# Start-up schedule of the block pipeline: first expert chunks of block 0 issued ahead of its turn, and the low-part split of w2 moved on GpSimd

A Trainium2 kernel in raw Bass, reviewed for correctness before it was run.

## The reference

~~~python
import numpy as np
import jax
import jax.numpy as jnp
def _softmax(x, axis=-1):
    return jax.nn.softmax(x, axis=axis)
def _gelu(x):
    return jax.nn.gelu(x, approximate=True)
def _silu(x):
    return jax.nn.silu(x)
def _sigmoid(x):
    return jax.nn.sigmoid(x)
def _layernorm(x, axis=-1, eps=1e-05):
    m = jnp.mean(x, axis=axis, keepdims=True)
    v = jnp.var(x, axis=axis, keepdims=True)
    return (x - m) / jnp.sqrt(v + eps)
def _scatter_add(tgt, idx, src, axis=0):
    return tgt.at[idx].add(src)
def _segment_sum(src, seg, n):
    return jax.ops.segment_sum(src, seg, n)
kernel_name = 'mk_adj_ffn_d1_adj_r2_36823b'
def setup_inputs(seed: int=0):
    np.random.seed(seed)
    _w = jnp.asarray
    def _rec_inputs():
        import jax
        import jax.numpy as jnp
        _gk = jax.random.key(seed)
        x = -0.0002928 + 1 * jax.random.normal(jax.random.fold_in(_gk, 1), (128, 64, 128), jnp.float32)
        _a = jax.random.bernoulli(jax.random.fold_in(_gk, 2), 0.125, (64, 64))
        _a = jnp.logical_or(_a, jnp.swapaxes(_a, -1, -2))
        _a = jnp.logical_or(_a, jnp.eye(64, dtype=bool))
        adj = _a.astype(jnp.int32)
        return (x, adj)
    x, adj = _rec_inputs()
    def _L0_gnn_setup():
        import jax, jax.numpy as jnp
        import numpy as np
        ALPHA = 0.2
        NEG_INF = -1000000000000.0
        key = jax.random.key(seed)
        k1, k2, k3, k4, k5 = jax.random.split(key, 5)
        B, N, C_in, C_out = (8, 1024, 128, 128)
        inp = jax.random.normal(k1, (B, N, C_in), dtype=jnp.float32)
        adj = jax.random.randint(k2, (N, N), 0, 2, dtype=jnp.int32)
        limit = 1.414 * np.sqrt(6.0 / (C_in + C_out))
        W1 = jax.random.uniform(k3, (C_in, C_out), jnp.float32, -limit, limit)
        W2 = jax.random.uniform(k4, (C_in, C_out), jnp.float32, -limit, limit)
        W3 = jax.random.uniform(k5, (C_in, C_out), jnp.float32, -limit, limit)
        return {'inp': inp, 'adj': adj, 'W1': W1, 'W2': W2, 'W3': W3}
    _L0_gnn_all = _L0_gnn_setup()
    _L0_gnn_in = {k: v for k, v in _L0_gnn_all.items() if k in ('W1', 'W2', 'W3')}
    del _L0_gnn_all
    def _L0_ffn_setup():
        import jax, jax.numpy as jnp
        import numpy as np
        N_EXPERTS = 8
        TOP_K = 2
        key = jax.random.key(seed)
        ks = jax.random.split(key, 5)
        B, T, C, E, H = (8, 1024, 128, 8, 341)
        scale = 1.0 / np.sqrt(C)
        return {'x': jax.random.normal(ks[0], (B, T, C), dtype=jnp.float32), 'router_w': jax.random.normal(ks[1], (E, C), dtype=jnp.float32) * scale, 'w1': jax.random.normal(ks[2], (E, H, C), dtype=jnp.float32) * scale, 'w2': jax.random.normal(ks[3], (E, C, H), dtype=jnp.float32) * (1.0 / np.sqrt(H)), 'w3': jax.random.normal(ks[4], (E, H, C), dtype=jnp.float32) * scale}
    _L0_ffn_all = _L0_ffn_setup()
    _L0_ffn_in = {k: v for k, v in _L0_ffn_all.items() if k in ('router_w', 'w1', 'w2', 'w3')}
    del _L0_ffn_all
    return {'x': x, 'adj': adj, 'L0_gnn_W1': _L0_gnn_in['W1'], 'L0_gnn_W2': _L0_gnn_in['W2'], 'L0_gnn_W3': _L0_gnn_in['W3'], 'L0_ffn_router_w': _L0_ffn_in['router_w'], 'L0_ffn_w1': _L0_ffn_in['w1'], 'L0_ffn_w2': _L0_ffn_in['w2'], 'L0_ffn_w3': _L0_ffn_in['w3']}
def reference(x, adj, L0_gnn_W1, L0_gnn_W2, L0_gnn_W3, L0_ffn_router_w, L0_ffn_w1, L0_ffn_w2, L0_ffn_w3):
    import jax
    import jax.numpy as jnp
    def _L0_gnn_ref(inp, adj, W1, W2, W3):
        import jax, jax.numpy as jnp
        import numpy as np
        ALPHA = 0.2
        NEG_INF = -1000000000000.0
        h1 = jnp.einsum('bnc,cd->bnd', inp, W1)
        h2 = jnp.einsum('bnc,cd->bnd', inp, W2)
        h3 = jnp.einsum('bnc,cd->bnd', inp, W3)
        e = jnp.einsum('bnd,bmd->bnm', h1, h2)
        e = jax.nn.leaky_relu(e, ALPHA)
        e = jnp.where(adj[None, :, :] > 0, e, NEG_INF)
        attention = jax.nn.softmax(e, axis=-1)
        h_prime = jnp.einsum('bnm,bmd->bnd', attention, h3)
        return jax.nn.relu(h_prime)
    def _L0_ffn_ref(x, router_w, w1, w2, w3):
        import jax, jax.numpy as jnp
        import numpy as np
        N_EXPERTS = 8
        TOP_K = 2
        B, T, C = x.shape
        flat = x.reshape(-1, C)
        logits = flat @ router_w.T
        probs = jax.nn.softmax(logits, axis=-1)
        topk_probs, topk_idx = jax.lax.top_k(probs, TOP_K)
        topk_probs = topk_probs / (jnp.sum(topk_probs, axis=-1, keepdims=True) + 1e-09)
        onehot = jax.nn.one_hot(topk_idx, N_EXPERTS, dtype=flat.dtype)
        gates = jnp.einsum('nk,nke->ne', topk_probs, onehot)
        h1 = jnp.einsum('nc,ehc->neh', flat, w1)
        h3 = jnp.einsum('nc,ehc->neh', flat, w3)
        h = jax.nn.silu(h1) * h3
        y = jnp.einsum('neh,ech->nec', h, w2)
        out = jnp.einsum('ne,nec->nc', gates, y)
        return out.reshape(B, T, C)
    x = x + _L0_gnn_ref(_layernorm(x, axis=-1), adj, L0_gnn_W1, L0_gnn_W2, L0_gnn_W3)
    x = x + _L0_ffn_ref(_layernorm(x, axis=-1), L0_ffn_router_w, L0_ffn_w1, L0_ffn_w2, L0_ffn_w3)
    return x
_drawn_inputs = setup_inputs
def setup_inputs(seed=0):
    import zlib
    import numpy as np
    out = dict(_drawn_inputs(seed))
    spreads = {}
    factors = {}
    for name, (base, spread) in spreads.items():
        noise = np.random.default_rng([zlib.crc32(name.encode()), seed]).standard_normal(out[name].shape)
        drawn = base * np.exp(spread * noise) if base else spread * noise
        out[name] = jnp.asarray(drawn.astype(out[name].dtype))
    for name, factor in factors.items():
        out[name] = (out[name] * factor).astype(out[name].dtype)
    return out
~~~

## The kernel before

This version passed the check below.

~~~python
from contextlib import ExitStack
import concourse.bass as bass
from concourse import mybir
BATCH, N, C = 128, 64, 128
E, H = 8, 341
P = 128
T = BATCH * N
BT = 512
NB = T // BT
TI = BT // P
FULL = H // P
REST = H - FULL * P
PURE = E * FULL
MIXED = -(-E * REST // P)
CH = PURE + MIXED
LAG = 4
ALPHA, NEG, EPS, TOP_EPS = 0.2, 1e12, 1e-5, 1e-9
TINY = 2.0 ** -126
SEGMENTS = []
for _k in range(MIXED):
    _p = 0
    while _p < P:
        _e = min((_k * P + _p) // REST, E - 1)
        _end = P if _e == E - 1 else min(P, (_e + 1) * REST - _k * P)
        SEGMENTS.append((_k, _p, _end, _e))
        _p = _end
SOON = 2
LATE_DMAS = 1 + len(SEGMENTS)
IDLE = range(29, 34)
HEAD = 18
def kernel_body(nc, x, adj, gnn_w1T, gnn_w2T, gnn_w3, routerT, w1T, w3T, w2, outT):
    fp32, fp32r, i32 = mybir.dt.float32, mybir.dt.float32r, mybir.dt.int32
    ALU, ACT, X = mybir.AluOpType, mybir.ActivationFunctionType, mybir.AxisListType.X
    PE, DVE, SCA, POOL, SP = nc.tensor, nc.vector, nc.scalar, nc.gpsimd, nc.sync
    x_blocks = x.rearrange("(b t p) c -> p b t c", t=TI, p=P)
    gate_rows = [nc.dram_tensor(f"gate_rows{i}", (E, BT), fp32).ap() for i in range(2)]
    with ExitStack() as ctx:
        def sb(name, shape, dt=fp32):
            return ctx.enter_context(nc.sbuf_tensor(name, shape, dt))
        def pair(name, shape, dt=fp32, n=2):
            return [sb(f"{name}{i}", shape, dt) for i in range(n)]
        def bank(name):
            return ctx.enter_context(nc.psum_tensor(name, [P, BT], fp32))
        def sem(name):
            return ctx.enter_context(nc.semaphore(name))
        ident = sb("ident", [P, P])
        adj_sb = sb("adj_sb", [P, N], i32)
        mask = sb("mask", [P, TI, N])
        no_edge = sb("no_edge", [P, TI, N])
        tie = sb("tie", [P, TI, E, E])
        minus_half, eps = sb("minus_half", [P, TI]), sb("eps", [P, TI])
        g1T, g2T, g3 = sb("g1T", [P, C]), sb("g2T", [P, C]), sb("g3", [P, C])
        scores_w = sb("scores_w", [P, C])
        rw = sb("rw", [P, P])
        rw_hi, rw_lo = sb("rw_hi", [P, P], fp32r), sb("rw_lo", [P, P], fp32r)
        w1_hi, w1_lo = sb("w1_hi", [P, CH, P], fp32r), sb("w1_lo", [P, CH, P], fp32r)
        w3_hi, w3_lo = sb("w3_hi", [P, CH, P], fp32r), sb("w3_lo", [P, CH, P], fp32r)
        w2_hi, w2_lo = sb("w2_hi", [P, CH, P], fp32r), sb("w2_lo", [P, CH, P], fp32r)
        gate = pair("gate", [P, E + MIXED, BT])
        w1_in = gate[1][:, 0:6, :].rearrange("p a b -> p (a b)")[:, 0:CH * P].rearrange("p (c k) -> p c k", k=P)
        w3_in = gate[1][:, 6:12, :].rearrange("p a b -> p (a b)")[:, 0:CH * P].rearrange("p (c k) -> p c k", k=P)
        w2_in = gate[0][:, E:E + 6, :].rearrange("p a b -> p (a b)")[:, 0:CH * P].rearrange("p (c k) -> p c k", k=P)
        x_in = pair("x_in", [P, TI, C])
        stats = sb("stats", [P, TI, 6])
        apart, squares = sb("apart", [P, TI]), sb("squares", [P, TI])
        mean, var_eps, rstd = sb("mean", [P, TI]), sb("var_eps", [P, TI]), sb("rstd", [P, TI])
        xn = sb("xn", [P, TI, C])
        xnT = sb("xnT", [P, BT])
        qT = sb("qT", [P, BT])
        v = sb("v", [P, TI, C])
        small_e = sb("small_e", [P, TI, N])
        scores = sb("scores", [P, TI, N])
        row_max = sb("row_max", [P, TI])
        probs = sb("probs", [P, TI, P])
        row_sum = sb("row_sum", [P, TI])
        row_scale = sb("row_scale", [P, TI])
        probsT = sb("probsT", [P, TI, P])
        att = sb("att", [P, TI, C])
        x2 = pair("x2", [P, TI, C])
        mean2, var_eps2, rstd2 = sb("mean2", [P, TI]), sb("var_eps2", [P, TI]), sb("rstd2", [P, TI])
        xn2 = sb("xn2", [P, TI, C])
        xT_hi, xT_lo = pair("xT_hi", [P, BT], fp32r), pair("xT_lo", [P, BT], fp32r)
        logitsT = sb("logitsT", [P, BT])
        logits = sb("logits", [P, TI, E])
        top = sb("top", [P, TI])
        shifted = sb("shifted", [P, TI, E])
        expo = sb("expo", [P, TI, E])
        total = sb("total", [P, TI])
        prob = sb("prob", [P, TI, E])
        above = sb("above", [P, TI, E, E])
        rank = sb("rank", [P, TI, E])
        gates = sb("gates", [P, TI, E])
        gatesT = sb("gatesT", [TI * E, P])
        act = pair("act", [P, BT])
        gated = pair("gated", [P, BT])
        hid = pair("hid", [P, BT], n=4)
        hid_hi, hid_lo = pair("hid_hi", [P, BT], fp32r, 4), pair("hid_lo", [P, BT], fp32r, 4)
        y_out = sb("y_out", [P, BT])
        h1_ps, h3_ps = [bank("h1_ps0"), bank("h1_ps1")], [bank("h3_ps0"), bank("h3_ps1")]
        y_ps = bank("y_ps")
        A, B, D = bank("att_ps0"), bank("att_ps1"), bank("router_ps")
        gnn_in, adj_in, x_arrived = sem("gnn_in"), sem("adj_in"), sem("x_arrived")
        w1_arrived, w3_arrived, w2_arrived = sem("w1_arrived"), sem("w3_arrived"), sem("w2_arrived")
        pool_step, ident_set, consts_set, masks_set = (sem(n) for n in ("pool_step", "ident_set", "consts_set", "masks_set"))
        wprod_ps, wprod_set, edges_set = sem("wprod_ps"), sem("wprod_set"), sem("edges_set")
        hi_split, lo_split_dve, lo_split_pool = sem("hi_split"), sem("lo_split_dve"), sem("lo_split_pool")
        att_step = sem("att_step")
        moments_set, rstd_set, xn_set, xT_ps, xT_set = (sem(n) for n in ("moments_set", "rstd_set", "xn_set", "xT_ps", "xT_set"))
        q_ps, q_set, v_ps, v_set, e_ps = (sem(n) for n in ("q_ps", "q_set", "v_ps", "v_set", "e_ps"))
        small_set, leaky_set, kept_set, masked_set, shifted_set = (sem(n) for n in ("small_set", "leaky_set", "kept_set", "masked_set", "shifted_set"))
        probs_set, scale_set, pT_ps, pT_set, pv_ps = (sem(n) for n in ("probs_set", "scale_set", "pT_ps", "pT_set", "pv_ps"))
        att_set, x2_set = sem("att_set"), sem("x2_set")
        router_step = sem("router_step")
        moments2_set, rstd2_set, xn2_set, x2T_ps, xhi_set = (sem(n) for n in ("moments2_set", "rstd2_set", "xn2_set", "x2T_ps", "xhi_set"))
        xlo_set, lgT_ps, lgT_set, lg_ps, lg_shifted = (sem(n) for n in ("xlo_set", "lgT_ps", "lgT_set", "lg_ps", "lg_shifted"))
        lg_exp, gates_set, gT_ps, gT_set = (sem(n) for n in ("lg_exp", "gates_set", "gT_ps", "gT_set"))
        rows_written, gate_soon, gate_late = sem("rows_written"), sem("gate_soon"), sem("gate_late")
        h1_done, h3_done, act_set, gated_set = (sem(n) for n in ("h1_done", "h3_done", "act_set", "gated_set"))
        hid_set, hhi_set, hlo_set, w2_done = (sem(n) for n in ("hid_set", "hhi_set", "hlo_set", "w2_done"))
        y_set, out_stored = sem("y_set"), sem("out_stored")
        graphs = [slice(0, N), slice(N, P)]
        def own_scores(at):
            return B[at, :].rearrange("p (t m) -> p t m", t=TI)[:, :, at]
        block = ctx.enter_context(nc.Block())
        def wait(eng, s, count):
            if not isinstance(count, int) or count > 0:
                eng.wait_ge(s, count)
        def over_blocks(eng, start, prepare, multiply, finish=None):
            def turn(b, par, chunks=True, next_block=True, block_after=True):
                for c in range(CH):
                    if chunks:
                        multiply(b, par, c)
                    if next_block:
                        prepare(b + 1, 1 - par, CH + c)
                    if block_after:
                        prepare(b + 2, par, c)
                    if chunks and finish:
                        finish(b, par, c)
            start()
            steps = [k for k in range(2 * CH) if k not in IDLE]
            for i, k in enumerate(steps):
                prepare(0, 0, k)
                if 0 <= i - HEAD < CH:
                    prepare(1, 1, i - HEAD)
            for k in range(len(steps) - HEAD, CH):
                prepare(1, 1, k)
            turn(0, 0)
            with eng.Fori(0, (NB - 4) // 2) as i:
                turn(i * 2 + 1, 1)
                turn(i * 2 + 2, 0)
            turn(NB - 3, 1)
            turn(NB - 2, 0, block_after=False)
            turn(NB - 1, 1, next_block=False, block_after=False)
        @block.sync
        def _(sp):
            def load_x(n, par):
                wait(sp, moments_set, n)
                sp.dma_start(x_in[par][:], x_blocks[:, n] if isinstance(n, int) else
                             x_blocks[:, bass.ds(n, 1)].rearrange("p b t c -> p (b t) c")).then_inc(x_arrived, 16)
            def load_gates(n, par):
                sp.wait_ge(gT_set, n + 1)
                sp.dma_start(gate_rows[par].rearrange("e (t p) -> t e p", t=TI), gatesT[:]).then_inc(rows_written, 16)
                sp.wait_ge(rows_written, n * 16 + 16)
                if isinstance(n, int) and n == 0:
                    sp.wait_ge(lo_split_dve, 3)
                    sp.wait_ge(lo_split_pool, 1)
                for e0, e1, signal in ((0, SOON, gate_soon), (SOON, E, gate_late)):
                    sp.dma_start(gate[par][:, e0:e1, :].rearrange("p e t -> p (e t)"),
                                 gate_rows[par][e0:e1].rearrange("e t -> (e t)").partition_broadcast(P)).then_inc(signal, 16)
                for k, p0, p1, e in SEGMENTS:
                    sp.dma_start(gate[par][p0:p1, E + k, :],
                                 gate_rows[par][e].partition_broadcast(p1 - p0)).then_inc(gate_late, 16)
            def store_out(n):
                sp.wait_ge(y_set, n + 1)
                sp.dma_start(outT[:, bass.ds(n * BT, BT)], y_out[:]).then_inc(out_stored, 16)
            def start():
                load_x(0, 0)
                sp.dma_start(g1T[:], gnn_w1T).then_inc(gnn_in, 16)
                sp.dma_start(g2T[:], gnn_w2T).then_inc(gnn_in, 16)
                sp.dma_start(g3[:], gnn_w3).then_inc(gnn_in, 16)
                sp.dma_start(rw[:], routerT).then_inc(gnn_in, 16)
                sp.dma_start(adj_sb[0:N, :], adj).then_inc(adj_in, 16)
                sp.dma_start(adj_sb[N:P, :], adj).then_inc(adj_in, 16)
                sp.dma_start(w1_in, w1T.rearrange("c (k h) -> c k h", h=P)).then_inc(w1_arrived, 16)
                sp.dma_start(w3_in, w3T.rearrange("c (k h) -> c k h", h=P)).then_inc(w3_arrived, 16)
                sp.dma_start(w2_in, w2.rearrange("(k h) c -> h k c", h=P)).then_inc(w2_arrived, 16)
                load_x(1, 1)
                load_x(2, 0)
                load_gates(0, 0)
            def turn(b, par, load=True, gates=True):
                if load:
                    load_x(b + 3, 1 - par)
                if not isinstance(b, int) or b > 0:
                    store_out(b - 1)
                if gates:
                    load_gates(b + 1, 1 - par)
            start()
            turn(0, 0)
            with sp.Fori(0, (NB - 4) // 2) as i:
                turn(i * 2 + 1, 1)
                turn(i * 2 + 2, 0)
            turn(NB - 3, 1, load=False)
            turn(NB - 2, 0, load=False)
            turn(NB - 1, 1, load=False, gates=False)
            store_out(NB - 1)
            sp.wait_ge(out_stored, NB * 16)
        @block.tensor
        def _(pe):
            def split_product(out, hi_w, lo_w, hi_x, lo_x, start=True, stop=True):
                PE.matmul(out, hi_w, hi_x, start=start, stop=False, skip_group_check=True)
                PE.matmul(out, hi_w, lo_x, start=False, stop=False, skip_group_check=True)
                return PE.matmul(out, lo_w, hi_x, start=False, stop=stop, skip_group_check=True)
            def prepare(n, par, k):
                if k == 5:
                    pe.wait_ge(xn_set, n + 1)
                    wait(pe, pT_set, n)
                    for t in range(TI):
                        last = PE.transpose(A[:, t * P:(t + 1) * P], xn[:, t, :], ident[:])
                    last.then_inc(xT_ps, 1)
                if k == 7:
                    pe.wait_ge(xT_set, n + 1)
                    wait(pe, att_set, n)
                    PE.matmul(B[:], scores_w[:], xnT[:], start=True, stop=True).then_inc(q_ps, 1)
                if k == 8:
                    for t in range(TI):
                        last = PE.matmul(A[:, t * P:(t + 1) * P], xnT[:, t * P:(t + 1) * P], g3[:],
                                         start=True, stop=True, skip_group_check=True)
                    last.then_inc(v_ps, 1)
                if k == 9:
                    pe.wait_ge(q_set, n + 1)
                    for t in range(TI):
                        at = slice(t * P, (t + 1) * P)
                        last = PE.matmul(B[:, at], qT[:, at], xnT[:, at], start=True, stop=True,
                                         skip_group_check=True)
                    last.then_inc(e_ps, 1)
                if k == 14:
                    pe.wait_ge(probs_set, n + 1)
                    pe.wait_ge(v_set, n + 1)
                    for t in range(TI):
                        last = PE.transpose(A[:, t * P:(t + 1) * P], probs[:, t, :], ident[:])
                    last.then_inc(pT_ps, 1)
                if k == 15:
                    pe.wait_ge(pT_set, n + 1)
                    for t in range(TI):
                        last = PE.matmul(B[:, t * P:(t + 1) * P], probsT[:, t, :], v[:, t, :],
                                         start=True, stop=True, skip_group_check=True)
                    last.then_inc(pv_ps, 1)
                if k == 23:
                    pe.wait_ge(xn2_set, n + 1)
                    wait(pe, gT_set, n)
                    for t in range(TI):
                        last = PE.transpose(D[:, t * P:(t + 1) * P], xn2[:, t, :], ident[:])
                    last.then_inc(x2T_ps, 1)
                if k == 25:
                    pe.wait_ge(xlo_set, n + 1)
                    if isinstance(n, int) and n == 0:
                        pe.wait_ge(lo_split_dve, 1)
                    split_product(D[:], rw_hi[:], rw_lo[:], xT_hi[par][:], xT_lo[par][:]).then_inc(lgT_ps, 1)
                if k == 27:
                    pe.wait_ge(lgT_set, n + 1)
                    for t in range(TI):
                        last = PE.transpose(D[:, t * P:(t + 1) * P], logitsT[:, t * P:(t + 1) * P], ident[:])
                    last.then_inc(lg_ps, 1)
                if k == 39:
                    pe.wait_ge(gates_set, n + 1)
                    PE.transpose(D[0:TI * E, 0:P], gates[:].rearrange("p t e -> p (t e)"),
                                 ident[:]).then_inc(gT_ps, 1)
            def start():
                pe.wait_ge(gnn_in, 64)
                PE.matmul(B[:, 0:C], g1T[:], g2T[:], start=True, stop=True).then_inc(wprod_ps, 1)
                pe.wait_ge(ident_set, 1)
                pe.wait_ge(wprod_set, 1)
            def multiply(b, par, c):
                g, i = b * CH + c, par * CH + c
                if c == 0:
                    pe.wait_ge(xlo_set, b + 1)
                    if isinstance(b, int) and b == 0:
                        pe.wait_ge(lo_split_dve, 3)
                wait(pe, act_set, g - 1)
                split_product(h1_ps[i % 2][:], w1_hi[:, c, :], w1_lo[:, c, :],
                              xT_hi[par][:], xT_lo[par][:]).then_inc(h1_done, 1)
                wait(pe, gated_set, g - 1)
                split_product(h3_ps[i % 2][:], w3_hi[:, c, :], w3_lo[:, c, :],
                              xT_hi[par][:], xT_lo[par][:]).then_inc(h3_done, 1)
                if c >= LAG:
                    pe.wait_ge(hlo_set, g - LAG + 1)
                    if c == LAG:
                        if isinstance(b, int) and b == 0:
                            pe.wait_ge(lo_split_pool, 1)
                        wait(pe, y_set, b)
                    split_product(y_ps[:], w2_hi[:, c - LAG, :], w2_lo[:, c - LAG, :],
                                  hid_hi[(i - LAG) % 4][:], hid_lo[(i - LAG) % 4][:],
                                  start=(c == LAG), stop=False).then_inc(w2_done, 1)
                    if c == LAG:
                        for t in range(TI):
                            PE.matmul(y_ps[:, t * P:(t + 1) * P], x2[par][:, t, :], ident[:],
                                      start=False, stop=False, skip_group_check=True)
                elif not isinstance(b, int) or b > 0:
                    tail_product(b, par, c)
            def tail_product(b, par, c):
                g, i = b * CH + c - LAG, (par * CH + c - LAG) % 4
                k = CH - LAG + c
                pe.wait_ge(hlo_set, g + 1)
                split_product(y_ps[:], w2_hi[:, k, :], w2_lo[:, k, :], hid_hi[i][:], hid_lo[i][:],
                              start=False, stop=(k == CH - 1)).then_inc(w2_done, 1)
            over_blocks(pe, start, prepare, multiply)
            for c in range(LAG):
                tail_product(NB, 0, c)
        @block.scalar
        def _(sc):
            def prepare(n, par, k):
                if k == 5:
                    sc.wait_ge(xT_ps, n + 1)
                    SCA.activation(xnT[:], A[:], ACT.Copy).then_inc(xT_set, 1)
                if k == 7:
                    sc.wait_ge(q_ps, n + 1)
                    SCA.activation(qT[:], B[:], ACT.Copy).then_inc(q_set, 1)
                if k == 9:
                    sc.wait_ge(e_ps, n + 1)
                    for at in graphs:
                        last = SCA.activation(small_e[at, :, :], own_scores(at), ACT.Copy, scale=ALPHA)
                    last.then_inc(small_set, 1)
                if k == 10:
                    sc.wait_ge(v_ps, n + 1)
                    SCA.activation(v[:].rearrange("p t c -> p (t c)"), A[:], ACT.Copy).then_inc(v_set, 1)
                if k == 12:
                    sc.wait_ge(shifted_set, n + 1)
                    for at in graphs:
                        last = SCA.activation(probs[at, :, at], scores[at, :, :], ACT.Exp)
                    last.then_inc(probs_set, 1)
                if k == 14:
                    sc.wait_ge(pT_ps, n + 1)
                    SCA.activation(probsT[:].rearrange("p t m -> p (t m)"), A[:], ACT.Copy).then_inc(pT_set, 1)
                if k == 16:
                    sc.wait_ge(pv_ps, n + 1)
                    sc.wait_ge(scale_set, n + 1)
                    for t in range(TI):
                        last = SCA.activation(att[:, t, :], B[:, t * P:(t + 1) * P], ACT.Relu,
                                              scale=row_scale[:, t:t + 1])
                    last.then_inc(att_set, 1)
                if k == 23:
                    sc.wait_ge(x2T_ps, n + 1)
                    wait(sc, h3_done, (n - 1) * CH)
                    SCA.activation(xT_hi[par][:], D[:], ACT.Copy).then_inc(xhi_set, 1)
                if k == 25:
                    sc.wait_ge(lgT_ps, n + 1)
                    SCA.activation(logitsT[:], D[:], ACT.Copy).then_inc(lgT_set, 1)
                if k == 34:
                    sc.wait_ge(lg_shifted, n + 1)
                    SCA.activation(expo[:].rearrange("p t e -> p (t e)"),
                                   shifted[:].rearrange("p t e -> p (t e)"), ACT.Exp).then_inc(lg_exp, 1)
                if k == 40:
                    sc.wait_ge(gT_ps, n + 1)
                    wait(sc, rows_written, n * 16)
                    SCA.activation(gatesT[:], D[0:TI * E, 0:P], ACT.Copy).then_inc(gT_set, 1)
                if isinstance(n, int) and n == 0 and k in WEIGHTS_AT:
                    w_in, hi, arrived = WEIGHTS_AT[k]
                    sc.wait_ge(arrived, 16)
                    SCA.activation(hi[:], w_in, ACT.Copy).then_inc(hi_split, 1)
            EXPONENTIALS_AT = 12
            WEIGHTS_AT = {7: (w1_in, w1_hi, w1_arrived), 14: (w3_in, w3_hi, w3_arrived),
                          16: (w2_in, w2_hi, w2_arrived)}
            def coarse(g, i):
                sc.wait_ge(hid_set, g + 1)
                wait(sc, w2_done, g - 3)
                SCA.activation(hid_hi[i % 4][:], hid[i % 4][:], ACT.Copy).then_inc(hhi_set, 1)
            def start():
                sc.wait_ge(wprod_ps, 1)
                SCA.activation(scores_w[:], B[:, 0:C], ACT.Copy).then_inc(wprod_set, 1)
                SCA.activation(rw_hi[:], rw[:], ACT.Copy).then_inc(hi_split, 1)
            def multiply(b, par, c):
                g, i = b * CH + c, par * CH + c
                if c == LAG and (not isinstance(b, int) or b > 0):
                    result(b - 1)
                sc.wait_ge(h1_done, g + 1)
                wait(sc, hid_set, g - 1)
                SCA.activation(act[i % 2][:], h1_ps[i % 2][:], ACT.Silu).then_inc(act_set, 1)
                if c != EXPONENTIALS_AT and (not isinstance(g, int) or g > 0):
                    coarse(g - 1, i - 1)
            def finish(b, par, c):
                if c == EXPONENTIALS_AT:
                    coarse(b * CH + c - 1, par * CH + c - 1)
            def result(n):
                sc.wait_ge(w2_done, n * CH + CH)
                wait(sc, out_stored, n * 16)
                SCA.activation(y_out[:], y_ps[:], ACT.Copy).then_inc(y_set, 1)
            over_blocks(sc, start, prepare, multiply, finish)
            coarse(NB * CH - 1, 2 * CH - 1)
            result(NB - 1)
        @block.vector
        def _(dve):
            ATT_STEPS, ROUTER_STEPS = 6, 16
            def att(instruction, n, j):
                instruction.then_inc(att_step, 1)
                dve.wait_ge(att_step, n * ATT_STEPS + j)
            def router(instruction, n, j):
                instruction.then_inc(router_step, 1)
                dve.wait_ge(router_step, n * ROUTER_STEPS + j)
            def even_odd(source):
                for t in range(TI):
                    last = DVE.bn_stats(stats[:, t, :], source[:, t, :])
                return last
            def moments(mean, var_eps, step, n):
                DVE.tensor_tensor(mean[:], stats[:, :, 1], stats[:, :, 4], ALU.add)
                DVE.tensor_tensor(apart[:], stats[:, :, 1], stats[:, :, 4], ALU.subtract)
                step(DVE.tensor_tensor(squares[:], stats[:, :, 2], stats[:, :, 5], ALU.add), n, 2)
                DVE.tensor_scalar(mean[:], mean[:], 0.5, None, ALU.mult)
                step(DVE.tensor_tensor(apart[:], apart[:], apart[:], ALU.mult), n, 3)
                step(DVE.scalar_tensor_tensor(squares[:], apart[:], C / 4, squares[:], ALU.mult, ALU.add), n, 4)
                return DVE.tensor_scalar(var_eps[:], squares[:], 1 / C, EPS, ALU.mult, ALU.add)
            def normalise(out, source, mean, rstd, tiles):
                for t in tiles:
                    last = DVE.tensor_scalar(out[:, t, :], source[:, t, :], mean[:, t:t + 1],
                                             rstd[:, t:t + 1], ALU.subtract, ALU.mult)
                return last
            def per_token(a, m):
                return a[:].unsqueeze(2).broadcast_to([P, TI, m])
            def prepare(n, par, k):
                if k == 1:
                    dve.wait_ge(x_arrived, n * 16 + 16)
                    even_odd(x_in[par]).then_inc(att_step, 1)
                if k == 2:
                    dve.wait_ge(att_step, n * ATT_STEPS + 1)
                    moments(mean, var_eps, att, n).then_inc(moments_set, 1)
                if k == 3:
                    dve.wait_ge(rstd_set, n + 1)
                    wait(dve, xT_ps, n)
                    normalise(xn, x_in[par], mean, rstd, (0, 1))
                if k == 4:
                    normalise(xn, x_in[par], mean, rstd, (2, 3)).then_inc(xn_set, 1)
                    if isinstance(n, int) and n == 0:
                        constants()
                if k == 9:
                    dve.wait_ge(small_set, n + 1)
                    for at in graphs:
                        last = DVE.tensor_tensor(scores[at, :, :], own_scores(at), small_e[at, :, :], ALU.max)
                    last.then_inc(leaky_set, 1)
                if k == 11:
                    dve.wait_ge(masked_set, n + 1)
                    att(DVE.reduce_max(row_max[:], scores[:], axis=X), n, 5)
                    DVE.tensor_tensor(scores[:], scores[:], per_token(row_max, N), ALU.subtract).then_inc(shifted_set, 1)
                if k == 13:
                    dve.wait_ge(probs_set, n + 1)
                    att(DVE.reduce_sum(row_sum[:], probs[:], axis=X), n, 6)
                    DVE.reciprocal(row_scale[:], row_sum[:]).then_inc(scale_set, 1)
                if k == 18:
                    dve.wait_ge(x2_set, n + 1)
                    even_odd(x2[par]).then_inc(router_step, 1)
                if k == 19:
                    dve.wait_ge(router_step, n * ROUTER_STEPS + 1)
                    moments(mean2, var_eps2, router, n).then_inc(moments2_set, 1)
                if k == 20:
                    dve.wait_ge(rstd2_set, n + 1)
                    wait(dve, x2T_ps, n)
                    normalise(xn2, x2[par], mean2, rstd2, (0, 1))
                if k == 21:
                    normalise(xn2, x2[par], mean2, rstd2, (2, 3)).then_inc(xn2_set, 1)
                if k == 23:
                    dve.wait_ge(xhi_set, n + 1)
                    DVE.tensor_tensor(xT_lo[par][:], D[:], xT_hi[par][:].bitcast(fp32),
                                      ALU.subtract).then_inc(xlo_set, 1)
                if k == 28:
                    dve.wait_ge(lg_ps, n + 1)
                    router(DVE.tensor_copy(logits[:], D[:].rearrange("p (t e) -> p t e", t=TI)[:, :, 0:E]), n, 5)
                    router(DVE.reduce_max(top[:], logits[:], axis=X), n, 6)
                    DVE.tensor_tensor(shifted[:], logits[:], per_token(top, E), ALU.subtract).then_inc(lg_shifted, 1)
                if k == 35:
                    dve.wait_ge(lg_exp, n + 1)
                    router(DVE.reduce_sum(total[:], expo[:], axis=X), n, 7)
                    router(DVE.reciprocal(top[:], total[:]), n, 8)
                    router(DVE.tensor_tensor(prob[:], expo[:], per_token(top, E), ALU.mult), n, 9)
                this = prob[:].unsqueeze(3).broadcast_to([P, TI, E, E])
                other = prob[:].unsqueeze(2).broadcast_to([P, TI, E, E])
                if k == 36:
                    router(DVE.tensor_tensor(above[:], other, this, ALU.subtract), n, 10)
                    DVE.tensor_tensor(above[:], above[:], tie[:], ALU.is_gt).then_inc(router_step, 1)
                if k == 37:
                    dve.wait_ge(router_step, n * ROUTER_STEPS + 11)
                    router(DVE.reduce_sum(rank[:], above[:], axis=X), n, 12)
                    router(DVE.scalar_tensor_tensor(gates[:], rank[:], 1.5, prob[:], ALU.is_lt, ALU.mult), n, 13)
                if k == 38:
                    router(DVE.reduce_sum(total[:], gates[:], axis=X), n, 14)
                    router(DVE.tensor_scalar_add(total[:], total[:], TOP_EPS), n, 15)
                    router(DVE.reciprocal(top[:], total[:]), n, 16)
                    DVE.tensor_tensor(gates[:], gates[:], per_token(top, E), ALU.mult).then_inc(gates_set, 1)
                if isinstance(n, int) and n == 0 and k in (11, 15):
                    w_in, hi, lo, count = {11: (w1_in, w1_hi, w1_lo, 2), 15: (w3_in, w3_hi, w3_lo, 3)}[k]
                    dve.wait_ge(hi_split, count)
                    DVE.tensor_tensor(lo[:], w_in, hi[:].bitcast(fp32), ALU.subtract).then_inc(lo_split_dve, 1)
            def fine(g, i):
                dve.wait_ge(hhi_set, g + 1)
                DVE.tensor_tensor(hid_lo[i % 4][:], hid[i % 4][:], hid_hi[i % 4][:].bitcast(fp32),
                                  ALU.subtract).then_inc(hlo_set, 1)
            def start():
                pass
            def constants():
                dve.wait_ge(adj_in, 32)
                DVE.tensor_scalar(mask[:], adj_sb[:].unsqueeze(1).broadcast_to([P, TI, N]), 0.0, None,
                                  ALU.is_gt).then_inc(edges_set, 1)
                dve.wait_ge(edges_set, 1)
                DVE.tensor_scalar(no_edge[:], mask[:], -1.0, NEG, ALU.add, ALU.mult)
                DVE.memset(probs[:], 0.0).then_inc(masks_set, 1)
                dve.wait_ge(hi_split, 1)
                DVE.tensor_tensor(rw_lo[:], rw[:], rw_hi[:].bitcast(fp32), ALU.subtract).then_inc(lo_split_dve, 1)
                dve.wait_ge(consts_set, 1)
            def multiply(b, par, c):
                g, i = b * CH + c, par * CH + c
                weight = c // FULL if c < PURE else E + c - PURE
                if c == 0:
                    dve.wait_ge(gate_soon, b * 16 + 16)
                if c == SOON * FULL:
                    dve.wait_ge(gate_late, (b + 1) * (16 * LATE_DMAS))
                dve.wait_ge(h3_done, g + 1)
                wait(dve, hid_set, g - 1)
                DVE.tensor_tensor(gated[i % 2][:], h3_ps[i % 2][:], gate[par][:, weight, :],
                                  ALU.mult).then_inc(gated_set, 1)
                if not isinstance(g, int) or g > 1:
                    fine(g - 2, i - 2)
            over_blocks(dve, start, prepare, multiply)
            for k in (2, 1):
                fine(NB * CH - k, 2 * CH - k)
        @block.gpsimd
        def _(pool):
            def prepare(n, par, k):
                if k == 2:
                    pool.wait_ge(moments_set, n + 1)
                    POOL.tensor_tensor(rstd[:], var_eps[:], minus_half[:], ALU.pow).then_inc(rstd_set, 1)
                if k == 10:
                    if isinstance(n, int) and n == 0:
                        pool.wait_ge(masks_set, 1)
                    pool.wait_ge(leaky_set, n + 1)
                    POOL.tensor_tensor(scores[:], scores[:], mask[:], ALU.mult).then_inc(kept_set, 1)
                    pool.wait_ge(kept_set, n + 1)
                    POOL.tensor_tensor(scores[:], scores[:], no_edge[:], ALU.add).then_inc(masked_set, 1)
                if k == 17:
                    pool.wait_ge(att_set, n + 1)
                    wait(pool, w2_done, (n - 2) * CH + 2 if not isinstance(n, int) or n >= 2 else 0)
                    POOL.tensor_tensor(x2[par][:], x_in[par][:], att[:], ALU.add).then_inc(x2_set, 1)
                if k == 19:
                    pool.wait_ge(moments2_set, n + 1)
                    POOL.tensor_tensor(rstd2[:], var_eps2[:], minus_half[:], ALU.pow).then_inc(rstd2_set, 1)
                if isinstance(n, int) and n == 0 and k == 19:
                    pool.wait_ge(hi_split, 4)
                    POOL.tensor_tensor(w2_lo[:], w2_in, w2_hi[:].bitcast(fp32), ALU.subtract).then_inc(lo_split_pool, 1)
            def start():
                POOL.memset(ident[:], 0.0).then_inc(pool_step, 1)
                pool.wait_ge(pool_step, 1)
                POOL.affine_select(out=ident[:], in_=ident[:], compare_op=ALU.not_equal, fill=1.0, base=0,
                                   pattern=[[-1, P]], channel_multiplier=1).then_inc(ident_set, 1)
                POOL.memset(tie[:], -TINY).then_inc(pool_step, 1)
                pool.wait_ge(pool_step, 2)
                POOL.affine_select(out=tie[:], in_=tie[:], compare_op=ALU.is_gt, fill=0.0, base=0,
                                   pattern=[[0, TI], [1, E], [-1, E]], channel_multiplier=0).then_inc(consts_set, 1)
                POOL.memset(minus_half[:], -0.5).then_inc(pool_step, 1)
                pool.wait_ge(pool_step, 3)
            def multiply(b, par, c):
                g, i = b * CH + c, par * CH + c
                pool.wait_ge(act_set, g + 1)
                pool.wait_ge(gated_set, g + 1)
                wait(pool, hlo_set, g - 3)
                POOL.tensor_tensor(hid[i % 4][:], act[i % 2][:], gated[i % 2][:], ALU.mult).then_inc(hid_set, 1)
            over_blocks(pool, start, prepare, multiply)
def hidden_order():
    whole = [e * H + k for e in range(E) for k in range(FULL * P)]
    rest = [e * H + FULL * P + k for e in range(E) for k in range(REST)]
    return whole + rest
def kernel(x, adj, L0_gnn_W1, L0_gnn_W2, L0_gnn_W3, L0_ffn_router_w, L0_ffn_w1, L0_ffn_w2, L0_ffn_w3):
    import numpy as np
    import concourse.bacc as bacc
    from concourse.bass_utils import run_bass_kernel_spmd
    def a(v):
        return np.asarray(v)
    order = hidden_order()
    pad = CH * P - len(order)
    router = np.pad(a(L0_ffn_router_w).T, ((0, 0), (0, P - E)))
    w1T = np.pad(a(L0_ffn_w1).reshape(E * H, C)[order].T, ((0, 0), (0, pad)))
    w3T = np.pad(a(L0_ffn_w3).reshape(E * H, C)[order].T, ((0, 0), (0, pad)))
    w2 = np.pad(a(L0_ffn_w2).transpose(0, 2, 1).reshape(E * H, C)[order], ((0, pad), (0, 0)))
    given = {
        "x_dram": a(x).reshape(T, C), "adj_dram": a(adj), "gnn_w1T_dram": a(L0_gnn_W1).T,
        "gnn_w2T_dram": a(L0_gnn_W2).T, "gnn_w3_dram": a(L0_gnn_W3), "router_dram": router,
        "w1T_dram": w1T, "w3T_dram": w3T, "w2_dram": w2,
    }
    given = {k: np.ascontiguousarray(v) for k, v in given.items()}
    nc = bacc.Bacc("TRN2", target_bir_lowering=False, num_devices=1)
    args = [nc.dram_tensor(k, v.shape, mybir.dt.from_np(v.dtype), kind="ExternalInput").ap()
            for k, v in given.items()]
    args.append(nc.dram_tensor("outT_dram", (C, T), mybir.dt.float32, kind="ExternalOutput").ap())
    kernel_body(nc, *args)
    got = run_bass_kernel_spmd(nc, [given], core_ids=[0]).results[0]["outT_dram"]
    return np.ascontiguousarray(got.T).reshape(BATCH, N, C)
~~~

## The change

The change aims to fill TensorE sooner during start-up by issuing the first two expert chunks of block 0 while the last preparation steps of block 1 are still being issued. `EARLY` names the preparation steps of block 1 before which chunks 0 and 1 go, and `turn(0, 0, begun=len(EARLY))` then starts block 0 at chunk 2. The subtraction that makes `w2_lo` moves on GpSimd from step 19 of block 0 to step 2 of block 1, so that it does not stand in front of work that block 0 needs. The empty `start` of VectorE is dropped.

~~~diff
--- before.py
+++ after.py
@@ -27,8 +27,9 @@
 SOON = 2
 LATE_DMAS = 1 + len(SEGMENTS)
 IDLE = range(29, 34)
 HEAD = 18
+EARLY = (18, 20)
 def kernel_body(nc, x, adj, gnn_w1T, gnn_w2T, gnn_w3, routerT, w1T, w3T, w2, outT):
     fp32, fp32r, i32 = mybir.dt.float32, mybir.dt.float32r, mybir.dt.int32
     ALU, ACT, X = mybir.AluOpType, mybir.ActivationFunctionType, mybir.AxisListType.X
     PE, DVE, SCA, POOL, SP = nc.tensor, nc.vector, nc.scalar, nc.gpsimd, nc.sync
@@ -125,27 +126,30 @@
         def wait(eng, s, count):
             if not isinstance(count, int) or count > 0:
                 eng.wait_ge(s, count)
         def over_blocks(eng, start, prepare, multiply, finish=None):
-            def turn(b, par, chunks=True, next_block=True, block_after=True):
+            def turn(b, par, begun=0, next_block=True, block_after=True):
                 for c in range(CH):
-                    if chunks:
+                    if c >= begun:
                         multiply(b, par, c)
                     if next_block:
                         prepare(b + 1, 1 - par, CH + c)
                     if block_after:
                         prepare(b + 2, par, c)
-                    if chunks and finish:
+                    if finish:
                         finish(b, par, c)
-            start()
+            if start:
+                start()
             steps = [k for k in range(2 * CH) if k not in IDLE]
             for i, k in enumerate(steps):
                 prepare(0, 0, k)
                 if 0 <= i - HEAD < CH:
                     prepare(1, 1, i - HEAD)
             for k in range(len(steps) - HEAD, CH):
+                if k in EARLY:
+                    multiply(0, 0, EARLY.index(k))
                 prepare(1, 1, k)
-            turn(0, 0)
+            turn(0, 0, begun=len(EARLY))
             with eng.Fori(0, (NB - 4) // 2) as i:
                 turn(i * 2 + 1, 1)
                 turn(i * 2 + 2, 0)
             turn(NB - 3, 1)
@@ -490,10 +494,8 @@
             def fine(g, i):
                 dve.wait_ge(hhi_set, g + 1)
                 DVE.tensor_tensor(hid_lo[i % 4][:], hid[i % 4][:], hid_hi[i % 4][:].bitcast(fp32),
                                   ALU.subtract).then_inc(hlo_set, 1)
-            def start():
-                pass
             def constants():
                 dve.wait_ge(adj_in, 32)
                 DVE.tensor_scalar(mask[:], adj_sb[:].unsqueeze(1).broadcast_to([P, TI, N]), 0.0, None,
                                   ALU.is_gt).then_inc(edges_set, 1)
@@ -515,9 +517,9 @@
                 DVE.tensor_tensor(gated[i % 2][:], h3_ps[i % 2][:], gate[par][:, weight, :],
                                   ALU.mult).then_inc(gated_set, 1)
                 if not isinstance(g, int) or g > 1:
                     fine(g - 2, i - 2)
-            over_blocks(dve, start, prepare, multiply)
+            over_blocks(dve, None, prepare, multiply)
             for k in (2, 1):
                 fine(NB * CH - k, 2 * CH - k)
         @block.gpsimd
         def _(pool):
@@ -538,9 +540,9 @@
                     POOL.tensor_tensor(x2[par][:], x_in[par][:], att[:], ALU.add).then_inc(x2_set, 1)
                 if k == 19:
                     pool.wait_ge(moments2_set, n + 1)
                     POOL.tensor_tensor(rstd2[:], var_eps2[:], minus_half[:], ALU.pow).then_inc(rstd2_set, 1)
-                if isinstance(n, int) and n == 0 and k == 19:
+                if isinstance(n, int) and n == 1 and k == 2:
                     pool.wait_ge(hi_split, 4)
                     POOL.tensor_tensor(w2_lo[:], w2_in, w2_hi[:].bitcast(fp32), ALU.subtract).then_inc(lo_split_pool, 1)
             def start():
                 POOL.memset(ident[:], 0.0).then_inc(pool_step, 1)
~~~

## The check

The check is the build for the chip, then a run in the instruction-level simulator with its race detector on. The run must end, and the outputs must be finite and agree with the reference within bounds. The ways it can end:

A. it passes
B. a data race: two accesses to the same memory (SBUF, PSUM or DRAM) that nothing orders, a PSUM bank conflict among them
C. a semaphore race: a wait that different increments can meet, or an increment or clear that is not ordered with a wait and can change what the wait sees
D. deadlock or hang: instructions wait on each other for ever, whether the build finds the cycle, the simulator stops, or the run times out
E. NaN or inf turns up in an output or on the way
F. wrong values: finite, but they differ from the reference by more than the check allows
G. a read of memory that was never written or still holds another tile's data, or an access out of bounds
H. the build refuses the kernel: no space, an operand or instruction that the hardware rules do not allow, or a check of the builder such as low-precision accumulation
I. the chip stops the program with an error

## The review, before the run

**Constants.** `FULL` = 2 and `REST` = 85. `PURE` = 16, `MIXED` = ceil(680/128) = 6, so `CH` = 22. `steps` is range(44) without 29..33, which leaves 39 entries. `HEAD` = 18 and `NB` = 16.

**Where the early chunks are issued (least trust).** The first start-up loop runs i = 0..38. For i = 18..38 it calls `prepare(1, 1, i - HEAD)`, which covers steps 0..20 of block 1. The second loop is `for k in range(len(steps) - HEAD, CH)`, that is range(21, 22), so its only k is 21.

The new test `if k in EARLY` sits in that second loop, and `EARLY = (18, 20)`. Steps 18 and 20 of block 1 are issued in the first loop (i = 36 and 38), where no test was added. `multiply(0, 0, 0)` and `multiply(0, 0, 1)` are therefore never called on any engine.

`turn(0, 0, begun=len(EARLY))` then skips c = 0 and 1 through `if c >= begun`. Chunks 0 and 1 of block 0 are issued nowhere.

**What follows at c = 2 of block 0 (g = 2).** Every chunk semaphore is still 0.
- TensorE runs `wait(pe, act_set, g - 1)`, so it needs `act_set` >= 1. Only ScalarE's Silu in `multiply` raises it, and none has been issued.
- ScalarE runs `sc.wait_ge(h1_done, g + 1)`, so it needs 3. Only TensorE's chunk products raise `h1_done`, and TensorE is stopped before its first one.
- VectorE needs `h3_done` >= 3, which also comes from TensorE.
- GpSimd needs `act_set` >= 3 and `gated_set` >= 3.
- SP stands in `load_x(3, 1)` on `moments_set` >= 3. VectorE would raise that in `prepare(2, 0, 2)`, which follows its blocked `multiply`.

TensorE and ScalarE wait on each other, and no engine has a later increment that frees them. The stop comes before the `Fori` loop.

**Does anything fail sooner?** Before c = 2 the turn issues only steps 22 and 23 of block 1 and steps 0 and 1 of block 2.
- Step 23 on TensorE needs `xn2_set` >= 2 and `gT_set` >= 1. Both come from start-up steps already issued (21 of block 1, 40 of block 0).
- Step 23 on ScalarE has `wait(sc, h3_done, (n - 1) * CH)`, which is 0 for n = 1 and so emits no wait. It writes `xT_hi[1]`, which nothing has read yet.
- Step 1 of block 2 on VectorE needs `x_arrived` >= 48. `load_x(2, 0)` was issued in SP's start once `moments_set` >= 2.

**The moved `w2_lo` split.** It now follows `prepare(1, 1, 2)` on GpSimd, at i = 20.
- Its `hi_split` >= 4 is met by `rw_hi` and the three entries of `WEIGHTS_AT`, the last at step 16 of block 0. GpSimd has already issued its step 17 work and the second reciprocal root of block 0, so no cycle arises.
- `w2_in` lies in `gate[0][:, E:E + 6, :]`. SP still holds `sp.wait_ge(lo_split_pool, 1)` before it loads gate rows there, so no overwrite is possible.
- TensorE's own wait on `lo_split_pool` sits at c == `LAG` and would still order its read of `w2_lo`.

**Other edits.** `if start:` handles the `None` that VectorE passes. `finish` acts only at c = 12, above `begun`. No caller still passes `chunks`. Shapes, dtypes, banks and arithmetic are untouched, so nothing suggests a build refusal.

**Skipped waits.** TensorE's `xlo_set` and `lo_split_dve` waits and VectorE's `gate_soon` wait at c == 0 disappear for block 0 with chunk 0. They cannot show as a race, because no chunk instruction of block 0 gets past its first wait.

Chances: A 2%, B 2%, C 1%, D 92%, E 0.5%, F 1%, G 0.5%, H 1%, I 0%.

Forecast: D

## The result

The version deadlocked.

~~~text
DeadlockException: Deadlock detected!
simulate(): machine quiescent with 40 timeline(s) still parked — deadlock:
  core 0 I-2298: parked on SemWait { wait: SyncWait { sync_type: semaphore, id: 157, ant_name: Some("h1_done"), wait_mode: sem_ge_imm, wait_value: Some(3), wait_reg: None }, receive_overhead_ns: 4 }
  core 0 I-324: parked on DeviceAcquire { device: Engine { engine: PE, component: WAIT_STAGE }, role: OTHER, parts: DeviceParts { mask: 65535, mode: 0 } }
  core 0 I-324: parked on SemWait { wait: SyncWait { sync_type: semaphore, id: 159, ant_name: Some("act_set"), wait_mode: sem_ge_imm, wait_value: Some(1), wait_reg: None }, receive_overhead_ns: 29 }
  core 0 I-325: parked on DeviceAcquire { device: Engine { engine: PE, component: WAIT_STAGE }, role: OTHER, parts: DeviceParts { mask: 65535, mode: 0 } }
  core 0 I-326: parked on DeviceAcquire { device: Engine { engine: PE, component: WAIT_STAGE }, role: OTHER, parts: DeviceParts { mask: 65535, mode: 0 } }
  core 0 I-328: parked on DeviceAcquire { device: Engine { engine: PE, component: WAIT_STAGE }, role: OTHER, parts: DeviceParts { mask: 65535, mode: 0 } }
  core 0 I-329: parked on DeviceAcquire { device: Engine { engine: PE, component: WAIT_STAGE }, role: OTHER, parts: DeviceParts { mask: 65535, mode: 0 } }
  core 0 I-330: parked on DeviceAcquire { device: Engine { engine: PE, component: WAIT_STAGE }, role: OTHER, parts: DeviceParts { mask: 65535, mode: 0 } }
  core 0 I-332: parked on DeviceAcquire { device: Engine { engine: PE, component: WAIT_STAGE }, role: OTHER, parts: DeviceParts { mask: 65535, mode: 0 } }
  core 0 I-333: parked on DeviceAcquire { device: Engine { engine: PE, component: WAIT_STAGE }, role: OTHER, parts: DeviceParts { mask: 65535, mode: 0 } }
  core 0 
~~~

## The repair

A later version passed the same check. Against the failing version:

~~~diff
--- before.py
+++ after.py
@@ -27,7 +27,7 @@
 SOON = 2
 LATE_DMAS = 1 + len(SEGMENTS)
 IDLE = range(29, 34)
-HEAD = 18
+HEAD = 21
 EARLY = (18, 20)
 def kernel_body(nc, x, adj, gnn_w1T, gnn_w2T, gnn_w3, routerT, w1T, w3T, w2, outT):
     fp32, fp32r, i32 = mybir.dt.float32, mybir.dt.float32r, mybir.dt.int32
~~~

## Why

`over_blocks` issues the start-up steps of block 1 in two loops, split by `HEAD`. The call for the early chunks was added to only one of them, and the early step numbers fall in the other.

`steps` is range(44) without 29 to 33, so it has 39 entries. With `HEAD = 18`, the first loop calls `prepare(1, 1, i - HEAD)` for i = 18 to 38, which issues steps 0 to 20 of block 1. The second loop is `for k in range(len(steps) - HEAD, CH):`, that is range(21, 22), so its only k is 21.

The new lines `if k in EARLY:` and `multiply(0, 0, EARLY.index(k))` stand in that second loop, and `EARLY = (18, 20)`. The test is never true. Then `turn(0, 0, begun=len(EARLY))` skips c = 0 and 1 through `if c >= begun:`. Chunks 0 and 1 of block 0 are issued on no engine.

The first chunk issued is c = 2 of block 0, with g = 2. At that point `h1_done`, `h3_done`, `act_set` and `gated_set` are all 0.

- In its `multiply`, TensorE first executes `wait(pe, act_set, g - 1)`, which needs 1. Its increment of `h1_done` comes after that, on the first product.
- In its `multiply`, ScalarE first executes `sc.wait_ge(h1_done, g + 1)`, which needs 3. Its increment of `act_set` comes after that, on the Silu.

Each engine's increment stands behind its own wait, so TensorE waits for ScalarE and ScalarE waits for TensorE. The tool shows both: I-2298 is parked on `h1_done` with `wait_value: Some(3)`, and I-324, on engine PE, is parked on `act_set` with `wait_value: Some(1)`. The thresholds assume that the two missing chunks had counted. Even if TensorE's chunk 2 had run, it would have raised `h1_done` only to 1.

By the code, VectorE (`h3_done` >= 3) and GpSimd (`act_set` >= 3) stop at the same chunk. SP stops at `moments_set` >= 3 in `load_x(3, 1)`. The printed part of the tool's list does not reach these.

The repair is the single line `HEAD = 21`. The first loop now covers i = 21 to 38, which is steps 0 to 17 of block 1. The second loop becomes range(18, 22). Its k = 18 calls `multiply(0, 0, 0)` and its k = 20 calls `multiply(0, 0, 1)`, so `begun=len(EARLY)` skips exactly the chunks already issued. The counts g line up again, and TensorE's waits on `act_set` and `gated_set` at chunks 0 and 1 have counts of -1 and 0, which `wait` leaves out.

This cures the fault, because the missing work is issued again. No wait was weakened. It holds only while `EARLY` lies at or above `len(steps) - HEAD`, and nothing in the repaired code checks that.

The moved `w2_lo` split and the `None` passed as VectorE's start stayed as they were in the version that passed, so they did not cause the deadlock. `HEAD = 21` also starts block 1 three start-up steps later relative to block 0; the runs do not show what that does to speed. Placing the test in the first loop as well, with `HEAD = 18`, should also issue the two chunks (not run).

## On a chip

Yes: the semaphore waits in the code can never be met, so the program would stop at the same place on a chip. The Trainium skill's page "Debugging Trainium Hangs" lists an unsatisfiable set of semaphore waits as a cause of kernel hangs, which end at the execution timeout; no chip run is shown.

## The review in hindsight

The review was right, and the deciding step was to evaluate the loop bounds with real numbers: "The second loop is `for k in range(len(steps) - HEAD, CH)`, that is range(21, 22), so its only k is 21." From there it followed `begun` to the two skipped chunks and worked out both thresholds, `act_set` >= 1 and `h1_done` >= 3. These are the two semaphore waits in the printed part of the tool's list.

It also checked what is issued before chunk 2, namely steps 22 and 23 of block 1 and steps 0 and 1 of block 2, so that no earlier failure would pre-empt the deadlock. It cleared the moved `w2_lo` split, and the later version passed with that split in the same place. No real flaw stands out.

## What to carry to other kernels

When work is taken out of one loop because another place is meant to issue it, list by number which iterations each place really covers, and check that every item is issued exactly once. A constant tested inside a loop, such as `EARLY`, depends on that loop's bounds, so work out the bounds from the other constants (`HEAD`, `CH`, `len(steps)`) before trusting the test. Where semaphore thresholds are computed from a global index, one skipped item can leave later waits short, so compare the first threshold after the skip with the increments really issued.
